# A change to a kernel

A Trainium2 kernel in raw Bass. Each change is traced through the code before it is run; then its result is given, and at the end why.

## The inputs

From the reference program:

~~~python
kernel_name = 'mk_xattn_ffn_d2_seqx_r4_a445f1'
~~~

The reference program's inputs, by name, type and shape:

~~~text
x: float32 [16, 128, 256]
ctx_1024: float32 [16, 128, 256]
mask_BxS2_if1: int32 [16, 128]
L0_xattn_igate_w: float32 [8, 768]
L0_xattn_igate_b: float32 [8]
L0_xattn_fgate_w: float32 [8, 768]
L0_xattn_fgate_b: float32 [8]
L0_xattn_ln_scale: float32 [256]
L0_ffn_w_gate: int32 [768, 256]
L0_ffn_w_up: int32 [768, 256]
L0_ffn_w_down: int32 [256, 768]
L1_xattn_W: float32 [256, 256]
L1_xattn_diagonal: float32 [256]
L1_ffn_w1_w: float32 [1024, 256]
L1_ffn_w1_s: float32 [1024]
L1_ffn_w2_w: float32 [1024, 256]
L1_ffn_w2_s: float32 [1024]
L1_ffn_h1_w: float32 [1024, 1024]
L1_ffn_h1_s: float32 [1024]
L1_ffn_h2_w: float32 [1024, 1024]
L1_ffn_h2_s: float32 [1024]
L1_ffn_w3_w: float32 [256, 1024]
L1_ffn_w3_s: float32 [256]
~~~

## The kernel

This version passes the check below. Parts that the changes do not touch are left out, as marked.

~~~python
from contextlib import ExitStack
import concourse.bass as bass
from concourse import mybir
from concourse.alu_op_type import AluOpType as ALU
ACT = mybir.ActivationFunctionType
F32 = mybir.dt.float32
F32R = mybir.dt.float32r
BF16 = mybir.dt.bfloat16
I32 = mybir.dt.int32
U16 = mybir.dt.uint16
AX = mybir.AxisListType
P = 128
NB, S, D = 16, 128, 256
NH, DH = 8, 32
KD = D // P
Q = 4
G = NB // Q
GT = Q * S
HB = 768
MB = HB // P
HD = 1024
MD = HD // P
VW = DH + 1
PVW = 3 * VW
UN = 2 * Q
RA = 3 + 3 * Q
MOVES = 16 * 6
MASKED = 1e30
BIG = 3e38
SCALE_B = 1.0 / 127.0
RS_DH = float(DH) ** -0.5
NEG = -10000.0
EXP_ONLY, EXP_AND_LN, SILU = 0, 6, 18
EPS = 1e-6
CONSTS = 16 * 10
NRAW = 2 * G
W_ALL = 2 * KD * HD + MD * D + 2 * MD * HD
SEC_W1, SEC_W2 = 0, KD * HD
SEC_W3 = 2 * KD * HD
SEC_H1 = SEC_W3 + MD * D
SEC_H2 = SEC_H1 + MD * HD
FLAG_BUFS = 4
FLAG_ITEMS = G * FLAG_BUFS
FLAG_W = W_ALL // FLAG_ITEMS
RING = 2
ITEMS_G = 3 * MD + 2
ROW = 4 * P
class Chain:
    def __init__(self, eng, sem, per, index):
        self.eng, self.sem, self.per, self.base, self.n = eng, sem, per, index * per, 0
    def step(self, ins):
        ins.then_inc(self.sem, 1)
        self.n += 1
    def settle(self):
        self.eng.wait_ge(self.sem, self.base + self.n)
    def settle_apart(self):
        self.settle()
        self.eng.sem_inc(self.sem, 1)
        self.n += 1
    def start_apart(self):
        self.eng.sem_inc(self.sem, 1)
        self.n += 1
    def end(self):
        assert self.n == self.per, (self.n, self.per)
def two_layers(nc, x_in, ctx_in, ctxT_in, mask_in, gw_in, gb_in, lns_in, l0gu_in, l0d_in, xaw_in, diag_in,
               w_all_in, s_cols_in, s3_in, ident_in, tri_in, ones_rows_in, out):
    es = ExitStack()
    base = [(nc.sbuf_base + ROW - 1) // ROW * ROW]
    sizes = {F32: 4, F32R: 4, I32: 4, BF16: 2, U16: 2}
    def place(at, name, shape, dt):
        n = sizes[dt]
        for d in shape[1:]:
            n *= d
        t = nc.alloc_sbuf_tensor_at(name, shape, dt, offset=at[0])
        at[0] += (n + 31) // 32 * 32
        return t
    def sem(name):
        return es.enter_context(nc.semaphore(name))
    with es:
        x = place(base, "x", [P, NB, D], F32)
        w1 = place(base, "w1", [P, KD, HD], F32R)
        w2 = place(base, "w2", [P, KD, HD], F32R)
        w3 = place(base, "w3", [P, MD, D], F32R)
        ring_at = [base[0] - 3 * KD * HD * 4]
        rawgu = place([ring_at[0]], "rawgu", [P, 2, KD, HB], F32)
        looked = place([ring_at[0]], "looked", [P, FLAG_BUFS, FLAG_W], F32)
        assert FLAG_BUFS * FLAG_W <= 3 * KD * HD
        ring = place(ring_at, "ring", [P, RING, MD, P], F32)
        rawd_at = [ring_at[0] + 2 * KD * HB * 4 - RING * MD * P * 4]
        rawd = place(rawd_at, "rawd", [P, 2, MB // 2, D], F32)
        rawx = place(rawd_at, "rawx", [P, KD, D], F32)
        CtB = place(rawd_at, "CtB", [P, 2, Q, S], F32)
        assert rawd_at[0] <= base[0]
        xT = place(base, "xT", [P, 2, 2, KD, GT], F32R)
        xn = place(base, "xn", [P, Q, D], F32)
        stage_at = [base[0]]
        stage = place(base, "stage", [P, 2, HD], F32)
        kstC = place([stage_at[0]], "kstC", [P, 2, KD, GT], F32)
        silD = place(stage_at, "silD", [P, 2, GT], F32)
        h32 = place(stage_at, "h32", [P, 2, GT], F32)
        xaw = place(base, "xaw", [P, 2, KD, D], F32R)
        idf = place(base, "idf", [P, P], F32)
        idb = place(base, "idb", [P, P], BF16)
# ... lines 104 to 117 left out
        facc = place(base, "facc", [P, 2 * G + FLAG_ITEMS], F32)
# ... lines 119 to 128 left out
        smx = place(base, "smx", [P, Q], F32)
        nmx = place(base, "nmx", [P, Q], F32)
        rsm = place(base, "rsm", [P, Q], F32)
        rrs = place(base, "rrs", [P, Q], F32)
        work = (base[0] + ROW - 1) // ROW * ROW
        r1 = [work]
        l0 = place(r1, "l0", [P, 2, 2, KD, HB], F32R)
        l0d = place(r1, "l0d", [P, 2, MB, D], F32R)
        kT = place(r1, "kT", [P, 2, 2, KD, GT], F32R)
        V = place(r1, "V", [P, 2, Q, NH + 2, VW], F32)
        c1 = [work]
        qr = place(c1, "qr", [P, KD, GT], F32)
        kr = place(c1, "kr", [P, KD, GT], F32)
        mf = place(c1, "mf", [P, Q, S], F32)
        sc = place(c1, "sc", [P, Q, S], F32)
        al = place(c1, "al", [P, Q, S], F32)
        alT = place(c1, "alT", [P, Q, S], F32)
        assert c1[0] <= work + 36 * 1024
        d1 = [work]
        hA = place(d1, "hA", [P, 2, MD, GT], F32R)
# ... lines 149 to 164 left out
        NR = NH * Q
# ... lines 166 to 173 left out
        Z = place(a3, "Z", [NR, 2, S], F32)
# ... lines 175 to 177 left out
        ET = place(a3, "ET", [P, 2, NR], F32)
        hm = place(a3, "hm", [P, 2, NH, DH], F32)
        assert a3[0] <= nc.sbuf_usable_end, a3[0]
        b3 = [r2b[0]]
        hB = place(b3, "hB", [P, 2, MB, GT], F32R)
        silB = place(b3, "silB", [P, 2, GT], F32)
        hfB = place(b3, "hfB", [P, 2, GT], F32)
        assert b3[0] <= nc.sbuf_usable_end, b3[0]
        ps = es.enter_context(nc.psum_tensor("ps", [P, 8, GT], F32))
        TR, EX, QK, PV = 0, 2, 4, 6
        GB, UB, OB = 2, 4, 6
        PJ, SCB, ATB = 2, 4, 5
        names = """x_first x_second x_rest ident_ld gw_ld consts mask_ld mask_free hi_ld
            raw_seen gw_lo gw_cast const_set mv_ready rstd_ready xn_ready tr_done xhi_done xlo_done x_free
            khi_done klo_done gate_done gate_copied gate_moved ab_ready ln_ready ncs_ready er_ready z_ready
            z_moved er_turned et_ready expo_done d_ready qk_done c_ready pv_done pv_used hstat_ready hrs_ready
            flag_used flag_sums flag_tot flag_ready l0_lo gu_done silu_ready hf_ready hhi_ready hlo_ready
            down_done xA_done xB_done kr_done qr_done krc_done qrc_done sc_done sm_ready al_ready at_done at_ready
            av_done xC_done d_pre d_sil d_h32 d_hi d_lo d_act d_out xD_done
            idb_ready dh_own ot_ready dve_prep dve_a2 dve_unit dve_b centred dve_d pool_own act_own out_done pe_own w_ld h1_ld h2_ld""".split()
        s = {n: sem(n) for n in names}
        qb_ld = [sem(f"qb_ld{i}") for i in range(2)]
        flag_ld = [sem(f"flag_ld{i}") for i in range(FLAG_BUFS)]
        ring_ld = [sem(f"ring_ld{i}") for i in range(RING)]
        ctxT_ld = [sem(f"ctxT_ld{i}") for i in range(2)]
        v_ld = [sem(f"v_ld{i}") for i in range(2)]
        Cts = (Ct, CtB)
        def tr_bank(c):
            return ps[:, TR + c, :]
        def move_rows(sp, u):
            for part in range(3):
                sp.dma_start(Rr[part:part + 1, u, :, :, :, :], zp[:, part, 0, :]).then_inc(s["z_moved"], 16)
                sp.dma_start(Lr[3 + part * Q:3 + part * Q + Q, u, :, :, :], zp[:, part, 1, :])\
                    .then_inc(s["z_moved"], 16)
        block = es.enter_context(nc.Block())
        @block.sync
        def _(sp):
# ... lines 215 to 229 left out
            sp.dma_start(kstA[:, :, :], ctxT_in[:, :, GT:2 * GT]).then_inc(ctxT_ld[1], 16)
            sp.wait_ge(s["const_set"], 3)
            def values(g, u):
                for q in range(Q):
                    sp.dma_start(V[:, u, q, 0:NH, 0:DH],
                                 ctx_in[Q * g + q].rearrange("t (h d) -> t h d", d=DH)).then_inc(v_ld[u], 16)
            def queries_in(g, u, q):
                if q == 0:
                    sp.wait_ge(s["xlo_done"], KD * (g + 1))
                    sp.wait_ge(s["xhi_done"], KD * (g + 1))
                sp.wait_ge(s["qk_done"], UN * g + 2 * q + 2)
                for j in range(Q):
                    sp.dma_start(Qb[DH * j:DH * j + DH, q % 2, :, :, j, :].bitcast(F32),
                                 xT[DH * j:DH * j + DH, u, :, :, q * S:(q + 1) * S].bitcast(F32))\
                        .then_inc(qb_ld[q % 2], 16)
            def gates_in(g):
                sp.wait_ge(s["gate_copied"], g + 1)
                sp.dma_start(gi[:, :], gsb[0:NH, :].rearrange("h (q t) -> h q t", q=Q)).then_inc(s["gate_moved"], 16)
                sp.dma_start(gf[:, :], gsb[NH:2 * NH, :].rearrange("h (q t) -> h q t", q=Q))\
                    .then_inc(s["gate_moved"], 16)
            def lead_in(g, u):
                values(g, u)
                queries_in(g, u, 0)
                sp.wait_ge(s["z_ready"], g + 1)
                move_rows(sp, u)
                queries_in(g, u, 1)
# ... lines 256 to 281 left out
                sp.dma_start(kstC[:, u, :, :], ctxT_in[:, :, u * GT:(u + 1) * GT]).then_inc(ctxT_ld[u], 16)
            sp.wait_ge(s["flag_sums"], 1)
            sp.wait_ge(s["pv_done"], NB + 2)
            with sp.Fori(0, G) as g:
                for m in range(FLAG_BUFS):
                    sp.wait_ge(s["flag_used"], FLAG_BUFS * g + m + 1)
                    sp.dma_start(looked[:, m, :], w_all_in[:, bass.ds((FLAG_BUFS * g + m) * FLAG_W, FLAG_W)])\
                        .then_inc(flag_ld[m], 16)
            with sp.Fori(0, 2) as i:
                for u in range(2):
                    g = 2 * i + u
                    gn = g + 1 if u == 0 else G // 2
                    sp.wait_ge(s["av_done"], Q * g + Q)
# ... lines 295 to 311 left out
                    def block_in(dst, src):
                        nonlocal n
                        if n < RING:
                            sp.wait_ge(s["d_out"], Q * g + 1)
                        else:
                            sp.wait_ge(s["d_pre"], 3 * MD * g + n - RING + 1)
                        sp.dma_start(dst, src).then_inc(ring_ld[n % RING], 16)
                        n += 1
# ... lines 320 to 330 left out
        def _(pool):
            own = [0]
            def step(ins):
                ins.then_inc(s["pool_own"], 1)
                own[0] += 1
            def settle():
                pool.wait_ge(s["pool_own"], own[0])
            step(nc.gpsimd.memset(mhalf[:, :], -0.5))
            step(nc.gpsimd.memset(gw[:, :, :, :].bitcast(F32), 0.0))
            nc.gpsimd.memset(Qb[:, 0, :, :, :, :].bitcast(F32), 0.0).then_inc(s["const_set"], 1)
            pool.wait_ge(s["gw_ld"], 16)
            step(nc.gpsimd.tensor_tensor(gsum[:, :, :], graw[:, KD:2 * KD, :], graw[:, 2 * KD:3 * KD, :], ALU.add))
            settle()
            def inv_root(n):
                pool.wait_ge(s["mv_ready"], n + 1)
                nc.gpsimd.tensor_tensor(rstd[:, :], ve[:, :], mhalf[:, :], ALU.pow).then_inc(s["rstd_ready"], 1)
            inv_root(0)
            W = 2 * NH
# ... lines 349 to 351 left out
            nc.gpsimd.tensor_tensor(gw[:, 1, 0:KD, 0:W], graw[:, 0:KD, :], gw[:, 0, 0:KD, 0:W], ALU.subtract)\
                .then_inc(s["gw_lo"], 1)
            nc.gpsimd.tensor_tensor(gw[:, 1, KD:2 * KD, 0:W], gsum[:, :, :], gw[:, 0, KD:2 * KD, 0:W], ALU.subtract)\
                .then_inc(s["gw_lo"], 1)
            def k_lo(n, kst, u):
                pool.wait_ge(s["khi_done"], n + 1)
                nc.gpsimd.tensor_tensor(kT[:, u, 1, :, :], kst, kT[:, u, 0, :, :], ALU.subtract)\
                    .then_inc(s["klo_done"], 1)
            k_lo(0, kstA[:, :, :], 0)
            nc.gpsimd.memset(V[:, :, :, :, :], 1.0).then_inc(s["const_set"], 1)
            inv_root(1)
            k_lo(1, kstA[:, :, :], 1)
            pool.wait_ge(s["z_moved"], MOVES)
            def pieces(i, u):
                gu = (slice(None), bass.ds(i, 1), u)
                pool.dma_start(l0[:, 0, bass.ds(i, 1), u, :], l0gu_in[gu]).then_inc(s["hi_ld"], 16)
                pool.dma_start(rawgu[:, bass.ds(i, 1), u, :], l0gu_in[gu]).then_inc(s["hi_ld"], 16)
                if u == 0:
                    pool.dma_start(xaw[:, 0, bass.ds(i, 1), :], xaw_in[:, bass.ds(i, 1), :]).then_inc(s["hi_ld"], 16)
                    pool.dma_start(rawx[:, bass.ds(i, 1), :], xaw_in[:, bass.ds(i, 1), :]).then_inc(s["hi_ld"], 16)
                else:
                    m = bass.ds(i * (MB // 2), MB // 2)
                    pool.dma_start(l0d[:, 0, m, :], l0d_in[:, m, :]).then_inc(s["hi_ld"], 16)
                    pool.dma_start(rawd[:, bass.ds(i, 1), :, :].rearrange("p a m w -> p (a m) w"), l0d_in[:, m, :])\
                        .then_inc(s["hi_ld"], 16)
            pieces(0, 0)
            def lows(i, u):
                nc.gpsimd.tensor_tensor(l0[:, 1, bass.ds(i, 1), u, :], rawgu[:, bass.ds(i, 1), u, :],
                                        l0[:, 0, bass.ds(i, 1), u, :], ALU.subtract).then_inc(s["l0_lo"], 1)
                if u == 0:
                    nc.gpsimd.tensor_tensor(xaw[:, 1, bass.ds(i, 1), :], rawx[:, bass.ds(i, 1), :],
                                            xaw[:, 0, bass.ds(i, 1), :], ALU.subtract).then_inc(s["l0_lo"], 1)
                else:
                    m = bass.ds(i * (MB // 2), MB // 2)
                    nc.gpsimd.tensor_tensor(l0d[:, 1, m, :], rawd[:, bass.ds(i, 1), :, :],
                                            l0d[:, 0, m, :], ALU.subtract).then_inc(s["l0_lo"], 1)
            def h_root(b, par):
                pool.wait_ge(s["hstat_ready"], b + 1)
                nc.gpsimd.tensor_tensor(hrs[:, par:par + 1], hve[:, par:par + 1], mhalf[:, 0:1], ALU.pow)\
                    .then_inc(s["hrs_ready"], 1)
            with pool.Fori(0, 2) as i:
                for u in range(2):
# ... lines 394 to 403 left out
                    h_root(Q * g, 0)
                    if u == 0:
                        inv_root(g + 2)
                    else:
                        with pool.If(i < 1):
                            inv_root(3)
                    pool.wait_ge(s["hi_ld"], 64 * (g + 1))
                    lows(i, u)
                    h_root(Q * g + 1, 1)
                    if u == 0:
                        pieces(i, 1)
                    else:
                        with pool.If(i < 1):
                            pieces(1, 0)
# ... lines 418 to 423 left out
            for k in range(MD):
                pool.dma_start(h1[:, k, :], w_all_in[:, SEC_H1 + k * HD:SEC_H1 + (k + 1) * HD])\
                    .then_inc(s["h1_ld"], 16)
            with pool.Fori(0, G) as g:
                inv_root(g + G + 2)
            pool.wait_ge(s["flag_sums"], 2)
            pool.dma_start(w1[:, :, :], w_all_in[:, SEC_W1:SEC_W2].rearrange("p (k f) -> p k f", k=KD))\
                .then_inc(s["w_ld"], 16)
            pool.dma_start(w2[:, :, :], w_all_in[:, SEC_W2:SEC_W3].rearrange("p (k f) -> p k f", k=KD))\
                .then_inc(s["w_ld"], 16)
            pool.dma_start(w3[:, :, :], w_all_in[:, SEC_W3:SEC_H1].rearrange("p (k f) -> p k f", k=MD))\
                .then_inc(s["w_ld"], 16)
            pool.wait_ge(s["down_done"], Q * G)
            with pool.Fori(0, 2) as i:
                for u in range(2):
                    g = 2 * i + u
                    for c in range(MD // G):
                        k = g * (MD // G) + c
                        pool.dma_start(h2[:, bass.ds(k, 1), :], w_all_in[:, bass.ds(k * HD + SEC_H2, HD)])\
                            .then_inc(s["h2_ld"], 16)
                    if u == 0:
# ... lines 445 to 464 left out
        def _(pe):
# ... lines 466 to 469 left out
            pe.sem_inc(s["d_out"], 1)
            def turn_x(n, first=False):
                pe.wait_ge(s["xn_ready"], n + 1)
                if not first:
                    pe.wait_ge(s["xlo_done"], KD * n)
                for c in range(KD):
                    for q in range(Q):
                        last = nc.tensor.transpose(ps[:, TR + c, q * S:(q + 1) * S], xn[:, q, c * P:(c + 1) * P],
                                                   idf[:, :])
                last.then_inc(s["tr_done"], 1)
            def three(o, lhs, rhs, first, last, weight_moves=False):
                mm(o, lhs(0), rhs(0), start=first, stop=False)
                mm(o, lhs(0), rhs(1), start=False, stop=False)
                return mm(o, lhs(1), rhs(0), start=False, stop=last)
            def two(o, lhs, rhs, first, last, weight_moves=False):
                mm(o, lhs(0), rhs(0), start=first, stop=False)
                if weight_moves:
                    return mm(o, lhs(1), rhs(0), start=False, stop=last)
                return mm(o, lhs(0), rhs(1), start=False, stop=last)
            def gates(g, u, ctx_first=False):
                bank = ps[:, QK, :] if ctx_first else tr_bank(0)
                chunks = list(range(2 * KD))
                if ctx_first:
                    chunks = chunks[KD:] + chunks[:KD]
                for n, c in enumerate(chunks):
                    if c == 0:
                        pe.wait_ge(s["xlo_done"], KD * (g + 1))
                    if c == KD:
                        pe.wait_ge(s["klo_done"], g + 1)
                    src = (lambda p, c=c: xT[:, u, p, c, :]) if c < KD else (lambda p, c=c: kT[:, u, p, c - KD, :])
                    last = three(bank, lambda p, c=c: gw[:, p, c, :], src, n == 0, n == 2 * KD - 1)
                last.then_inc(s["gate_done"], 1)
            def turn_e(g):
                pe.wait_ge(s["er_ready"], g + 1)
                pe.sem_inc(s["pe_own"], 1)
                nc.tensor.transpose(ps[:, TR + 1, 0:NR], Er[:, :], idf[0:NR, 0:NR]).then_inc(s["er_turned"], 1)
            def expo(g, u, k):
                q, quad = k // 2, k % 2
                n = UN * g + k
                if k == 0:
                    pe.wait_ge(s["z_moved"], MOVES * (g + 1))
                pe.wait_ge(s["d_ready"], n + 1)
                mm(ps[:, EX + quad, :], Lr[:, u, quad, q, :], Rr[:, u, :, quad, q, :],
                   start=True, stop=False)
                mm(ps[:, EX + quad, :], idb[:, :], tri[:, :, :], start=False, stop=True)\
                    .then_inc(s["expo_done"], 1)
            def qk(g, u, k):
                q, quad = k // 2, k % 2
                n = UN * g + k
                if quad == 0:
                    pe.wait_ge(qb_ld[q % 2], 64 * (2 * g + q // 2 + 1))
                pe.wait_ge(s["c_ready"], n + 1)
                three(ps[:, QK + quad, :], lambda p: kT[:, u, p, quad, q * S:(q + 1) * S],
                      lambda p: Qb[:, q % 2, p, quad, :, :], True, True).then_inc(s["qk_done"], 1)
            def pv(b, par, nth, q):
                if q == 0:
                    pe.wait_ge(v_ld[par], 16 * Q * nth)
                pe.wait_ge(s["pv_used"], b + 1)
                for quad in range(2):
                    pe.wait_ge(s["c_ready"], 2 * b + quad + 3)
                    for j in range(Q):
                        h = Q * quad + j
                        last = mm(ps[:, PV + quad, j * PVW:(j + 1) * PVW], Cts[q % 2][:, quad, j, :],
                                  V[:, par, q, h:h + 3, :], start=True, stop=True)
                last.then_inc(s["pv_done"], 1)
            pe.wait_ge(s["ident_ld"], 16)
            turn_x(0, True)
            pe.wait_ge(s["gw_lo"], 2)
            pe.wait_ge(s["idb_ready"], 1)
            gates(0, 0, ctx_first=True)
            turn_x(1)
            pe.wait_ge(s["gate_copied"], 1)
            pe.wait_ge(s["consts"], CONSTS)
            pe.wait_ge(s["xlo_done"], 2 * KD)
            turn_e(0)
            with pe.Fori(0, 2) as i:
# ... lines 546 to 564 left out
                    def ahead():
                        pe.wait_ge(s["gate_copied"], gn + 1)
                        pe.wait_ge(s["et_ready"], gn + 1)
                        turn_x(g + 2 if u == 0 else 3)
                    if u == 0:
                        ahead()
                    else:
                        more(ahead)
            pe.wait_ge(s["flag_sums"], 1)
            pe.wait_ge(s["d_ready"], UN * G + 2)
            mm(ps[0:1, EX, 0:1], fsum[:, 0:1], onec[:, :], start=True, stop=True).then_inc(s["flag_tot"], 1)
            pv(NB - 1, 1, 2, Q - 1)
            pe.wait_ge(s["l0_lo"], NRAW)
            pe.wait_ge(s["c_ready"], UN * G + 2)
            pe.wait_ge(s["flag_ready"], 1)
            flag_reg = pe.value_load(fint[0:1, 0:1])
            def stage_b(general):
                by = three if general else two
                with pe.Fori(0, 2) as i:
                    for u in range(2):
                        g = 2 * i + u
                        gn = g + 1 if u == 0 else G // 2
                        pe.wait_ge(s["xlo_done"], KD * (G + g + 1))
                        for m in range(MB):
                            n = MB * g + m
                            for a, (bank, used) in enumerate(((GB, "silu_ready"), (UB, "hf_ready"))):
                                pe.wait_ge(s[used], n + 1)
                                for c in range(KD):
                                    last = by(ps[:, bank + m % 2, :],
                                                 lambda p: l0[:, p, a, c, m * P:(m + 1) * P],
                                                 lambda p: xT[:, u, p, c, :], c == 0, c == KD - 1)
                            last.then_inc(s["gu_done"], 1)
                        turn_x(G + g + 1)
                        def down(q, ks):
                            for k in ks:
                                if q == 0:
                                    pe.wait_ge(s["hlo_ready"], MB * g + k + 3)
                                last = by(ps[:, OB + q % 2, 0:D], lambda p: hB[:, p, k, q * S:(q + 1) * S],
                                          lambda p: l0d[:, p, k, :], k == 0, k == MB - 1, weight_moves=True)
                            if k == MB - 1:
                                last.then_inc(s["down_done"], 1)
                        pe.wait_ge(s["pv_used"], NB + 1)
                        for q in range(2):
                            pe.wait_ge(s["xB_done"], Q * g + q + 1)
                            down(q, range(MB - 2))
                        for k in (MB - 2, MB - 1):
                            for q in range(2):
                                down(q, (k,))
                        for q in range(2, Q):
                            pe.wait_ge(s["xB_done"], Q * g + q + 1)
                            down(q, range(MB))
# ... lines 616 to 620 left out
            def keys(g, u):
                pe.wait_ge(s["klo_done"], G + g + 1)
                for m in range(KD):
                    pe.wait_ge(s["qrc_done"], KD * g + m + 1)
                    for c in range(KD):
                        last = three(ps[:, PJ + m, :], lambda p: xaw[:, p, c, m * P:(m + 1) * P],
                                     lambda p: kT[:, u, p, c, :], c == 0, c == KD - 1)
                    last.then_inc(s["kr_done"], 1)
            def queries(g, u):
                pe.wait_ge(s["xlo_done"], KD * (2 * G + g + 1))
                for m in range(KD):
                    pe.wait_ge(s["krc_done"], KD * g + m + 1)
                    for c in range(KD):
                        last = three(ps[:, PJ + m, :], lambda p: xaw[:, p, c, m * P:(m + 1) * P],
                                     lambda p: xT[:, u, p, c, :], c == 0, c == KD - 1)
                    last.then_inc(s["qr_done"], 1)
            pe.wait_ge(s["flag_sums"], 2)
            mm(ps[0:1, OB, 0:1], fsum[:, 1:2], onec[:, :], start=True, stop=True).then_inc(s["flag_tot"], 1)
            keys(0, 0)
            queries(0, 0)
            pe.wait_ge(s["flag_ready"], 2)
            flag_reg = pe.value_load(fint[0:1, 1:2])
            with pe.Fori(0, 2) as i:
                for u in range(2):
# ... lines 645 to 665 left out
                    for q in range(Q):
                        mm(ps[:, OB + q // 2, (q % 2) * D:(q % 2 + 1) * D].rearrange("p (h d) -> p h d", d=DH),
                           alT[:, q, :], V[:, u, q, 0:NH, 0:DH], start=True, stop=True).then_inc(s["av_done"], 1)
            pe.wait_ge(s["w_ld"], 48)
            pe.wait_ge(s["h1_ld"], 16 * MD)
            pe.wait_ge(s["h2_ld"], 16 * MD)
            def wide(o, lhs, rhs, k, n_k, general):
                for p in range(2):
                    a, b = lhs(k, p), rhs(k, p)
                    if general:
                        a, b = a.bitcast(F32), b.bitcast(F32)
                    last = mm(o, a, b, start=(k == 0 and p == 0), stop=(k == n_k - 1 and p == 1))
                return last
            def stage_d(general):
                with pe.Fori(0, 2) as i:
                    for u in range(2):
# ... lines 682 to 685 left out
                        def block_wait():
                            if general:
                                pe.wait_ge(ring_ld[item % RING], 16 * ((ITEMS_G // RING) * g + item // RING + 1))
                        def block_free(last, name):
                            nonlocal item
                            last.then_inc(s[name], 1)
                            item += 1
                        pe.wait_ge(s["xlo_done"], KD * (3 * G + g + 1))
                        for m in range(MD):
                            block_wait()
# ... lines 696 to 753 left out
        def _(act):
            fn = nc.scalar.activation
            act.sem_inc(s["flag_used"], FLAG_BUFS)
# ... lines 757 to 759 left out
            def x_hi(n, par):
                for c in range(KD):
                    act.wait_ge(s["tr_done"], n + 1)
                    fn(xT[:, par, 0, c, :], tr_bank(c), ACT.Copy).then_inc(s["xhi_done"], 1)
            def k_hi(nth, kst, par):
                act.wait_ge(ctxT_ld[par], 16 * nth)
                fn(kT[:, par, 0, :, :], kst, ACT.Copy).then_inc(s["khi_done"], 1)
            def gate_copy(g, bank=TR):
                act.wait_ge(s["gate_done"], g + 1)
                fn(gsb[:, :], ps[0:2 * NH, bank, :], ACT.Copy).then_inc(s["gate_copied"], 1)
            def log_part(g):
                act.wait_ge(s["ab_ready"], g + 1)
                fn(fl[:, :], fab[:, :], ACT.Exp, scale=-1.0).then_inc(s["act_own"], 1)
                act.wait_ge(s["act_own"], g + 1)
                fn(fl[:, :], fl[:, :], ACT.Ln, bias=1.0).then_inc(s["ln_ready"], 1)
            def floor_part(g):
                act.wait_ge(s["ncs_ready"], g + 1)
                fn(Er[:, :], Er[:, :], ACT.Exp).then_inc(s["er_ready"], 1)
            def low_sum(view, to, name):
                low = view.bitcast(U16).rearrange("p (w a) -> p w a", a=2)[:, :, 0:1]
                fn(view.rearrange("p (w a) -> p w a", a=1), low, ACT.Copy, accum_out=to).then_inc(s[name], 1)
            def table_set(n):
                nc.scalar.add_instruction(mybir.InstLoadActFuncSet(name=nc.get_next_instruction_name(),
                                                                   engine=mybir.EngineType.Activation,
                                                                   act_func_set_id=n))
            table_set(EXP_AND_LN)
            k_hi(1, kstA[:, :, :], 0)
# ... lines 787 to 792 left out
            with act.Fori(0, 2) as i:
                for u in range(2):
# ... lines 795 to 797 left out
                    for k in range(UN):
# ... lines 799 to 811 left out
                            more(lambda: gate_copy(gn))
                        if k == 3:
                            more(lambda: log_part(gn))
                        if k == 4:
                            more(lambda: floor_part(gn))
                        if k == UN - 1:
                            act.wait_ge(s["l0_lo"], 2 * g + 2)
                            low_sum(rawgu[:, bass.ds(i, 1), u, :].rearrange("p a w -> p (a w)"),
                                    facc[:, bass.ds(2 * g, 1)], "raw_seen")
                            if u == 1:
                                low_sum(rawd[:, bass.ds(i, 1), :, :].rearrange("p a m w -> p (a m w)"),
                                        facc[:, bass.ds(2 * g + 1, 1)], "raw_seen")
                            if u == 0:
                                x_hi(g + 2, u)
                            else:
                                more(lambda: x_hi(3, u))
            act.wait_ge(s["raw_seen"], G + G // 2)
            fn(facc[:, 0:2 * G], facc[:, 0:2 * G], ACT.Copy, accum_out=fsum[:, 0:1]).then_inc(s["flag_sums"], 1)
            act.wait_ge(s["qk_done"], UN * G + 4)
            for u in range(2):
                k_hi(3, kstC[:, u, :, :], u)
            table_set(SILU)
            act.wait_ge(s["xA_done"], NB)
            def look(g, m):
                act.wait_ge(flag_ld[m], 16 * (g + 1))
                low_sum(looked[:, m, :], facc[:, bass.ds(FLAG_BUFS * g + m + 2 * G, 1)], "flag_used")
            with act.Fori(0, 2) as i:
                for u in range(2):
                    g = 2 * i + u
                    gn = g + 1 if u == 0 else G // 2
                    for m in range(MB + 1):
                        n = MB * g + m
                        if m < MB:
                            act.wait_ge(s["gu_done"], n + 1)
                            act.wait_ge(s["hf_ready"], n + 1)
                            fn(silB[:, m % 2, :], ps[:, GB + m % 2, :], ACT.Silu, scale=SCALE_B)\
                                .then_inc(s["silu_ready"], 1)
                        if m:
                            act.wait_ge(s["hf_ready"], n + 2)
                            fn(hB[:, 0, m - 1, :], hfB[:, (m - 1) % 2, :], ACT.Copy).then_inc(s["hhi_ready"], 1)
                        if m in (1, 3):
                            look(g, m // 2)
                    x_hi(G + g + 1, 1 - u)
                    look(g, 2)
                    look(g, 3)
            act.wait_ge(s["flag_used"], FLAG_ITEMS + FLAG_BUFS)
            fn(facc[:, 2 * G:], facc[:, 2 * G:], ACT.Copy, accum_out=fsum[:, 1:2]).then_inc(s["flag_sums"], 1)
            def relu_keys(g):
                for m in range(KD):
                    act.wait_ge(s["kr_done"], KD * g + m + 1)
                    fn(kr[:, m, :], ps[:, PJ + m, :], ACT.Relu).then_inc(s["krc_done"], 1)
            table_set(EXP_ONLY)
            act.wait_ge(s["down_done"], NB)
            relu_keys(0)
            with act.Fori(0, 2) as i:
# ... lines 867 to 880 left out
            with act.Fori(0, 2) as i:
                for u in range(2):
# ... lines 883 to 886 left out
                    for m in range(MD + 1):
# ... lines 888 to 892 left out
                        if m:
                            act.wait_ge(s["d_h32"], MD * g + m + 2)
                            fn(dst[:, 0, m - 1, :], h32[:, (m - 1) % 2, :], ACT.Copy).then_inc(s["d_hi"], 1)
                    for idx in range(MD, 3 * MD):
                        m, L = idx % MD, idx // MD
# ... lines 898 to 908 left out
        def _(dve):
# ... lines 910 to 923 left out
            def x_stats(n, b0):
                ch = Chain(dve, s["dve_prep"], 2 * Q + 1, n)
                for q in range(Q):
                    ch.step(v.bn_stats(st6[:, q, :], x[:, b0 + q, :]))
                ch.settle_apart()
                for q in range(Q):
                    ch.step(v.bn_aggr(mv[:, q, :], st6[:, q, :]))
                ch.settle()
                ch.end()
                v.tensor_scalar(ve[:, :], mv[:, :, 1], 1e-5, None, ALU.add).then_inc(s["mv_ready"], 1)
            def x_norm(n, b0):
                dve.wait_ge(s["rstd_ready"], n + 1)
                for q in range(Q):
                    last = v.tensor_scalar(xn[:, q, :], x[:, b0 + q, :], mv[:, q, 0:1], rstd[:, q:q + 1],
                                           ALU.subtract, ALU.mult)
                last.then_inc(s["xn_ready"], 1)
            def x_lo(n, par):
                for c in range(KD):
                    dve.wait_ge(s["xhi_done"], KD * n + c + 1)
                    v.tensor_tensor(xT[:, par, 1, c, :], tr_bank(c), xT[:, par, 0, c, :], ALU.subtract)\
                        .then_inc(s["xlo_done"], 1)
            A2 = 9
            def gate_a(g):
                dve.wait_ge(s["gate_moved"], 32 * (g + 1))
                ch = Chain(dve, s["dve_a2"], A2, g)
                ch.step(v.tensor_scalar(fmn[:, :], gf[:, :], gb[:, 1:2], None, ALU.add))
                ch.settle()
                v.scalar_tensor_tensor(out=fab[:, :], in0=fmn[:, :], scalar=-1.0, in1=fmn[:, :], op0=ALU.mult,
                                       op1=ALU.max).then_inc(s["ab_ready"], 1)
                return ch
            def gate_b(g, ch):
# ... lines 955 to 967 left out
                ch.settle()
                v.tensor_tensor(Er[:, :], Z[:, 0, :], cs[:, :], ALU.subtract).then_inc(s["ncs_ready"], 1)
            def gate_c(g, ch):
                ch.step(v.tensor_copy(zp[:, 0, :, :], Z[:, :, :]))
                ch.settle()
                ch.step(v.tensor_tensor(zr[:, :, :], Z[:, :, :], zp[:, 0, :, :], ALU.subtract))
                ch.settle()
                ch.step(v.tensor_copy(zp[:, 1, :, :], zr[:, :, :]))
                ch.settle()
                v.tensor_tensor(zp[:, 2, :, :], zr[:, :, :], zp[:, 1, :, :], ALU.subtract).then_inc(s["z_ready"], 1)
                ch.end()
            def floor_copy(g, par):
                dve.wait_ge(s["er_turned"], g + 1)
                v.tensor_scalar(ET[:, par, :], ps[:, TR + 1, 0:NR], EPS, None, ALU.add).then_inc(s["et_ready"], 1)
            def weigh(g, k):
                n, q, quad = UN * g + k, k // 2, k % 2
                dve.wait_ge(s["d_ready"], n + 3)
                dve.wait_ge(s["qk_done"], n + 5)
                dve.wait_ge(s["pv_done"], Q * g + q + 1)
                v.scalar_tensor_tensor(out=Cts[q % 2][:, quad, :, :].rearrange("p j t -> p (j t)"),
                                       in0=ps[:, QK + quad, :], scalar=RS_DH,
                                       in1=Dt[:, quad, :, :].rearrange("p j t -> p (j t)"),
                                       op0=ALU.mult, op1=ALU.mult).then_inc(s["c_ready"], 1)
            def centre(b, par):
                h = hm[:, par, :, :].rearrange("p h d -> p (h d)")
                dve.wait_ge(s["hrs_ready"], b + 1)
                v.scalar_tensor_tensor(out=h, in0=h, scalar=hmv[:, par, 0:1], in1=lns[:, :],
                                       op0=ALU.subtract, op1=ALU.mult).then_inc(s["centred"], 1)
            def add_on(b, par):
                dve.wait_ge(s["centred"], b + 1)
                v.scalar_tensor_tensor(out=x[:, b, :], in0=hm[:, par, :, :].rearrange("p h d -> p (h d)"),
                                       scalar=hrs[:, par:par + 1], in1=x[:, b, :],
                                       op0=ALU.mult, op1=ALU.add).then_inc(s["xA_done"], 1)
            def head_norm(b, q):
                centre(b, q % 2)
                add_on(b, q % 2)
            def finish(b, par, q, norm=False):
                if norm:
                    centre(b - 1, (q - 1) % 2)
# ... lines 1007 to 1034 left out
            v.memset(facc[:, :], 0.0)
            v.memset(Qb[:, 1, :, :, :, :].bitcast(F32), 0.0).then_inc(s["const_set"], 1)
            dve.wait_ge(s["x_first"], 16)
            x_stats(0, 0)
# ... lines 1039 to 1065 left out
                            def close():
                                finish(last, 1 - u, Q - 1, norm=True)
# ... lines 1068 to 1093 left out
            dve.wait_ge(s["flag_tot"], 1)
            v.tensor_scalar(fint[:, 0:1], ps[0:1, EX, 0:1], 0.0, None, ALU.is_gt).then_inc(s["flag_ready"], 1)
            finish(NB - 1, 1, Q - 1, norm=True)
            head_norm(NB - 1, Q - 1)
            dve.wait_ge(s["xA_done"], NB)
            with dve.Fori(0, 2) as i:
                for u in range(2):
# ... lines 1101 to 1105 left out
                    for m in range(MB + 1):
# ... lines 1107 to 1115 left out
                        if m:
                            dve.wait_ge(s["hhi_ready"], n)
                            v.tensor_tensor(hB[:, 1, m - 1, :], hfB[:, (m - 1) % 2, :], hB[:, 0, m - 1, :],
                                            ALU.subtract).then_inc(s["hlo_ready"], 1)
                    for q in range(Q):
                        if q == 2:
                            x_lo(G + g + 1, 1 - u)
                        dve.wait_ge(s["down_done"], Q * g + q + 1)
                        b = Q * g + q
                        v.scalar_tensor_tensor(out=x[:, b, :], in0=ps[:, OB + q % 2, 0:D], scalar=SCALE_B,
# ... lines 1126 to 1129 left out
            def scale_queries(g):
                for m in range(KD):
                    dve.wait_ge(s["qr_done"], KD * g + m + 1)
                    v.tensor_scalar(qr[:, m, :], ps[:, PJ + m, :], 0.0, diag[:, m:m + 1], ALU.max, ALU.mult)\
                        .then_inc(s["qrc_done"], 1)
            dve.wait_ge(s["flag_tot"], 2)
            v.tensor_scalar(fint[:, 1:2], ps[0:1, OB, 0:1], 0.0, None, ALU.is_gt).then_inc(s["flag_ready"], 1)
            scale_queries(0)
            with dve.Fori(0, 2) as i:
                for u in range(2):
# ... lines 1140 to 1151 left out
                    ch.settle()
                    v.tensor_scalar(nmx[:, :], smx[:, :], -1.0, None, ALU.mult).then_inc(s["sm_ready"], 1)
                    x_lo(2 * G + g + 1, 1 - u)
                    if u == 0:
# ... lines 1156 to 1178 left out
            with dve.Fori(0, 2) as i:
                for u in range(2):
# ... lines 1181 to 1184 left out
                    for m in range(MD + 1):
# ... lines 1186 to 1191 left out
                        if m:
                            dve.wait_ge(s["d_hi"], MD * g + m)
                            v.tensor_tensor(dst[:, 1, m - 1, :], h32[:, (m - 1) % 2, :], dst[:, 0, m - 1, :],
                                            ALU.subtract).then_inc(s["d_lo"], 1)
                    for idx in range(MD, 3 * MD):
                        m, L = idx % MD, idx // MD
# ... lines 1198 to 1220 left out
def if_later(eng, i, f):
    with eng.If(i > 0):
        f()
def if_more(eng, i, f):
    with eng.If(i < 1):
        f()
def kernel(x, ctx_1024, mask_BxS2_if1, L0_xattn_igate_w, L0_xattn_igate_b, L0_xattn_fgate_w, L0_xattn_fgate_b,
# ... lines 1228 to 1233 left out
    def rows(w):
        t = np.asarray(w).T
        return np.ascontiguousarray(t.reshape(t.shape[0] // P, P, t.shape[1]).transpose(1, 0, 2))
    def cols(v):
        return np.asarray(v).reshape(-1, P).T
# ... lines 1239 to 1277 left out
    args = {k: nc.dram_tensor(k, a.shape, mybir.dt.from_np(a.dtype), kind="ExternalInput").ap()
            for k, a in arrays.items()}
    args["out"] = nc.dram_tensor("out", (NB, S, D), F32, kind="ExternalOutput").ap()
# ... lines 1281 to 1284 left out
~~~

## The check

Each version is built for the chip and then run in the instruction-level simulator with its race detector on. The run must end, and the outputs must be finite and agree with the reference within bounds. A version can fail by a data race, a semaphore race, a deadlock, NaN or inf, wrong values, a read of memory that it has not written, or a refusal by the build. The simulator fills memory that was never written with NaN and refuses most reads of bytes that still belong to an earlier tile.

## Change 1, to the kernel above

~~~diff
--- before.py
+++ after.py
@@ -33,7 +33,6 @@
 EXP_ONLY, EXP_AND_LN, SILU = 0, 6, 18
 EPS = 1e-6
 CONSTS = 16 * 10
-NRAW = 2 * G
 W_ALL = 2 * KD * HD + MD * D + 2 * MD * HD
 SEC_W1, SEC_W2 = 0, KD * HD
 SEC_W3 = 2 * KD * HD
@@ -83,14 +82,13 @@
         w3 = place(base, "w3", [P, MD, D], F32R)
         ring_at = [base[0] - 3 * KD * HD * 4]
         rawgu = place([ring_at[0]], "rawgu", [P, 2, KD, HB], F32)
-        looked = place([ring_at[0]], "looked", [P, FLAG_BUFS, FLAG_W], F32)
-        assert FLAG_BUFS * FLAG_W <= 3 * KD * HD
         ring = place(ring_at, "ring", [P, RING, MD, P], F32)
         rawd_at = [ring_at[0] + 2 * KD * HB * 4 - RING * MD * P * 4]
         rawd = place(rawd_at, "rawd", [P, 2, MB // 2, D], F32)
         rawx = place(rawd_at, "rawx", [P, KD, D], F32)
         CtB = place(rawd_at, "CtB", [P, 2, Q, S], F32)
         assert rawd_at[0] <= base[0]
+        w_end = base[0]
         xT = place(base, "xT", [P, 2, 2, KD, GT], F32R)
         xn = place(base, "xn", [P, Q, D], F32)
         stage_at = [base[0]]
@@ -132,8 +130,14 @@
         rrs = place(base, "rrs", [P, Q], F32)
         work = (base[0] + ROW - 1) // ROW * ROW
         r1 = [work]
-        l0 = place(r1, "l0", [P, 2, 2, KD, HB], F32R)
-        l0d = place(r1, "l0d", [P, 2, MB, D], F32R)
+        l0 = place(r1, "l0", [P, 2, KD, HB], F32R)
+        l0d = place(r1, "l0d", [P, MB, D], F32R)
+        lows_at = [r1[0]]
+        unused = place([r1[0]], "unused", [P, 2 * HB], F32)
+        looked = [place(lows_at, f"looked{m}", [P, FLAG_W], F32) for m in range(FLAG_BUFS - 1)]
+        looked.append(place([w_end - 6 * HD], f"looked{FLAG_BUFS - 1}", [P, FLAG_W], F32))
+        r1[0] += (2 * KD * HB + MB * D) * 4
+        assert lows_at[0] <= r1[0] and FLAG_W * 4 <= 6 * HD
         kT = place(r1, "kT", [P, 2, 2, KD, GT], F32R)
         V = place(r1, "V", [P, 2, Q, NH + 2, VW], F32)
         c1 = [work]
@@ -285,7 +289,7 @@
             with sp.Fori(0, G) as g:
                 for m in range(FLAG_BUFS):
                     sp.wait_ge(s["flag_used"], FLAG_BUFS * g + m + 1)
-                    sp.dma_start(looked[:, m, :], w_all_in[:, bass.ds((FLAG_BUFS * g + m) * FLAG_W, FLAG_W)])\
+                    sp.dma_start(looked[m][:, :], w_all_in[:, bass.ds((FLAG_BUFS * g + m) * FLAG_W, FLAG_W)])\
                         .then_inc(flag_ld[m], 16)
             with sp.Fori(0, 2) as i:
                 for u in range(2):
@@ -364,27 +368,20 @@
             pool.wait_ge(s["z_moved"], MOVES)
             def pieces(i, u):
                 gu = (slice(None), bass.ds(i, 1), u)
-                pool.dma_start(l0[:, 0, bass.ds(i, 1), u, :], l0gu_in[gu]).then_inc(s["hi_ld"], 16)
+                pool.dma_start(l0[:, bass.ds(i, 1), u, :], l0gu_in[gu]).then_inc(s["hi_ld"], 16)
                 pool.dma_start(rawgu[:, bass.ds(i, 1), u, :], l0gu_in[gu]).then_inc(s["hi_ld"], 16)
                 if u == 0:
                     pool.dma_start(xaw[:, 0, bass.ds(i, 1), :], xaw_in[:, bass.ds(i, 1), :]).then_inc(s["hi_ld"], 16)
                     pool.dma_start(rawx[:, bass.ds(i, 1), :], xaw_in[:, bass.ds(i, 1), :]).then_inc(s["hi_ld"], 16)
                 else:
                     m = bass.ds(i * (MB // 2), MB // 2)
-                    pool.dma_start(l0d[:, 0, m, :], l0d_in[:, m, :]).then_inc(s["hi_ld"], 16)
+                    pool.dma_start(l0d[:, m, :], l0d_in[:, m, :]).then_inc(s["hi_ld"], 16)
                     pool.dma_start(rawd[:, bass.ds(i, 1), :, :].rearrange("p a m w -> p (a m) w"), l0d_in[:, m, :])\
                         .then_inc(s["hi_ld"], 16)
             pieces(0, 0)
-            def lows(i, u):
-                nc.gpsimd.tensor_tensor(l0[:, 1, bass.ds(i, 1), u, :], rawgu[:, bass.ds(i, 1), u, :],
-                                        l0[:, 0, bass.ds(i, 1), u, :], ALU.subtract).then_inc(s["l0_lo"], 1)
-                if u == 0:
-                    nc.gpsimd.tensor_tensor(xaw[:, 1, bass.ds(i, 1), :], rawx[:, bass.ds(i, 1), :],
-                                            xaw[:, 0, bass.ds(i, 1), :], ALU.subtract).then_inc(s["l0_lo"], 1)
-                else:
-                    m = bass.ds(i * (MB // 2), MB // 2)
-                    nc.gpsimd.tensor_tensor(l0d[:, 1, m, :], rawd[:, bass.ds(i, 1), :, :],
-                                            l0d[:, 0, m, :], ALU.subtract).then_inc(s["l0_lo"], 1)
+            def lows(i):
+                nc.gpsimd.tensor_tensor(xaw[:, 1, bass.ds(i, 1), :], rawx[:, bass.ds(i, 1), :],
+                                        xaw[:, 0, bass.ds(i, 1), :], ALU.subtract).then_inc(s["l0_lo"], 1)
             def h_root(b, par):
                 pool.wait_ge(s["hstat_ready"], b + 1)
                 nc.gpsimd.tensor_tensor(hrs[:, par:par + 1], hve[:, par:par + 1], mhalf[:, 0:1], ALU.pow)\
@@ -407,8 +404,9 @@
                     else:
                         with pool.If(i < 1):
                             inv_root(3)
-                    pool.wait_ge(s["hi_ld"], 64 * (g + 1))
-                    lows(i, u)
+                    if u == 0:
+                        pool.wait_ge(s["hi_ld"], 64 * (g + 1))
+                        lows(i)
                     h_root(Q * g + 1, 1)
                     if u == 0:
                         pieces(i, 1)
@@ -427,13 +425,13 @@
             with pool.Fori(0, G) as g:
                 inv_root(g + G + 2)
             pool.wait_ge(s["flag_sums"], 2)
+            pool.wait_ge(s["down_done"], Q * G)
             pool.dma_start(w1[:, :, :], w_all_in[:, SEC_W1:SEC_W2].rearrange("p (k f) -> p k f", k=KD))\
                 .then_inc(s["w_ld"], 16)
             pool.dma_start(w2[:, :, :], w_all_in[:, SEC_W2:SEC_W3].rearrange("p (k f) -> p k f", k=KD))\
                 .then_inc(s["w_ld"], 16)
             pool.dma_start(w3[:, :, :], w_all_in[:, SEC_W3:SEC_H1].rearrange("p (k f) -> p k f", k=MD))\
                 .then_inc(s["w_ld"], 16)
-            pool.wait_ge(s["down_done"], Q * G)
             with pool.Fori(0, 2) as i:
                 for u in range(2):
                     g = 2 * i + u
@@ -481,11 +479,9 @@
                 mm(o, lhs(0), rhs(0), start=first, stop=False)
                 mm(o, lhs(0), rhs(1), start=False, stop=False)
                 return mm(o, lhs(1), rhs(0), start=False, stop=last)
-            def two(o, lhs, rhs, first, last, weight_moves=False):
+            def both(o, lhs, rhs, first, last):
                 mm(o, lhs(0), rhs(0), start=first, stop=False)
-                if weight_moves:
-                    return mm(o, lhs(1), rhs(0), start=False, stop=last)
-                return mm(o, lhs(0), rhs(1), start=False, stop=last)
+                return mm(o, lhs(1), rhs(1), start=False, stop=last)
             def gates(g, u, ctx_first=False):
                 bank = ps[:, QK, :] if ctx_first else tr_bank(0)
                 chunks = list(range(2 * KD))
@@ -574,12 +570,18 @@
             pe.wait_ge(s["d_ready"], UN * G + 2)
             mm(ps[0:1, EX, 0:1], fsum[:, 0:1], onec[:, :], start=True, stop=True).then_inc(s["flag_tot"], 1)
             pv(NB - 1, 1, 2, Q - 1)
-            pe.wait_ge(s["l0_lo"], NRAW)
+            pe.wait_ge(s["hi_ld"], 64 * G)
             pe.wait_ge(s["c_ready"], UN * G + 2)
             pe.wait_ge(s["flag_ready"], 1)
             flag_reg = pe.value_load(fint[0:1, 0:1])
             def stage_b(general):
-                by = three if general else two
+                def up_w(a, c, m):
+                    at = slice(m * P, (m + 1) * P)
+                    return rawgu[:, a, c, at] if general else l0[:, a, c, at]
+                def down_w(k):
+                    return rawd[:, k // (MB // 2), k % (MB // 2), :] if general else l0d[:, k, :]
+                def seen(view):
+                    return view.bitcast(F32) if general else view
                 with pe.Fori(0, 2) as i:
                     for u in range(2):
                         g = 2 * i + u
@@ -590,17 +592,17 @@
                             for a, (bank, used) in enumerate(((GB, "silu_ready"), (UB, "hf_ready"))):
                                 pe.wait_ge(s[used], n + 1)
                                 for c in range(KD):
-                                    last = by(ps[:, bank + m % 2, :],
-                                                 lambda p: l0[:, p, a, c, m * P:(m + 1) * P],
-                                                 lambda p: xT[:, u, p, c, :], c == 0, c == KD - 1)
+                                    last = both(ps[:, bank + m % 2, :], lambda p: up_w(a, c, m),
+                                                lambda p: seen(xT[:, u, p, c, :]), c == 0, c == KD - 1)
                             last.then_inc(s["gu_done"], 1)
                         turn_x(G + g + 1)
                         def down(q, ks):
                             for k in ks:
                                 if q == 0:
                                     pe.wait_ge(s["hlo_ready"], MB * g + k + 3)
-                                last = by(ps[:, OB + q % 2, 0:D], lambda p: hB[:, p, k, q * S:(q + 1) * S],
-                                          lambda p: l0d[:, p, k, :], k == 0, k == MB - 1, weight_moves=True)
+                                last = both(ps[:, OB + q % 2, 0:D],
+                                            lambda p: seen(hB[:, p, k, q * S:(q + 1) * S]),
+                                            lambda p: down_w(k), k == 0, k == MB - 1)
                             if k == MB - 1:
                                 last.then_inc(s["down_done"], 1)
                         pe.wait_ge(s["pv_used"], NB + 1)
@@ -634,6 +636,7 @@
                         last = three(ps[:, PJ + m, :], lambda p: xaw[:, p, c, m * P:(m + 1) * P],
                                      lambda p: xT[:, u, p, c, :], c == 0, c == KD - 1)
                     last.then_inc(s["qr_done"], 1)
+            pe.wait_ge(s["l0_lo"], KD)
             pe.wait_ge(s["flag_sums"], 2)
             mm(ps[0:1, OB, 0:1], fsum[:, 1:2], onec[:, :], start=True, stop=True).then_inc(s["flag_tot"], 1)
             keys(0, 0)
@@ -775,9 +778,9 @@
             def floor_part(g):
                 act.wait_ge(s["ncs_ready"], g + 1)
                 fn(Er[:, :], Er[:, :], ACT.Exp).then_inc(s["er_ready"], 1)
-            def low_sum(view, to, name):
+            def low_sum(view, to, name, over=None):
                 low = view.bitcast(U16).rearrange("p (w a) -> p w a", a=2)[:, :, 0:1]
-                fn(view.rearrange("p (w a) -> p w a", a=1), low, ACT.Copy, accum_out=to).then_inc(s[name], 1)
+                fn((view if over is None else over).rearrange("p (w a) -> p w a", a=1), low, ACT.Copy, accum_out=to).then_inc(s[name], 1)
             def table_set(n):
                 nc.scalar.add_instruction(mybir.InstLoadActFuncSet(name=nc.get_next_instruction_name(),
                                                                    engine=mybir.EngineType.Activation,
@@ -815,12 +818,12 @@
                         if k == 4:
                             more(lambda: floor_part(gn))
                         if k == UN - 1:
-                            act.wait_ge(s["l0_lo"], 2 * g + 2)
+                            act.wait_ge(s["hi_ld"], 64 * (g + 1))
                             low_sum(rawgu[:, bass.ds(i, 1), u, :].rearrange("p a w -> p (a w)"),
-                                    facc[:, bass.ds(2 * g, 1)], "raw_seen")
+                                    facc[:, bass.ds(2 * g, 1)], "raw_seen", unused[:, 0:HB])
                             if u == 1:
                                 low_sum(rawd[:, bass.ds(i, 1), :, :].rearrange("p a m w -> p (a m w)"),
-                                        facc[:, bass.ds(2 * g + 1, 1)], "raw_seen")
+                                        facc[:, bass.ds(2 * g + 1, 1)], "raw_seen", unused[:, HB:2 * HB])
                             if u == 0:
                                 x_hi(g + 2, u)
                             else:
@@ -834,7 +837,7 @@
             act.wait_ge(s["xA_done"], NB)
             def look(g, m):
                 act.wait_ge(flag_ld[m], 16 * (g + 1))
-                low_sum(looked[:, m, :], facc[:, bass.ds(FLAG_BUFS * g + m + 2 * G, 1)], "flag_used")
+                low_sum(looked[m][:, :], facc[:, bass.ds(FLAG_BUFS * g + m + 2 * G, 1)], "flag_used")
             with act.Fori(0, 2) as i:
                 for u in range(2):
                     g = 2 * i + u
~~~

### Trace

1. Hunks in order.
 - `NRAW` is dropped.
 - `looked` becomes four tensors. `w_end` marks the end of `w3`.
 - `l0` and `l0d` lose their low halves, and `unused` and `looked0..2` sit in the freed bytes. `looked3` sits at `w_end - 6 * HD`.
 - SP writes `looked[m]`.
 - Pool: `pieces` targets the new shapes, and `lows(i)` handles only `xaw`. The wait on `hi_ld` and the call to `lows` now happen only for `u == 0`.
 - Pool: the `down_done` wait moves ahead of the w1/w2/w3 loads.
 - PE: `two` becomes `both`. PE waits on `hi_ld` for 64*G and stage B picks raw or rounded weights. `l0_lo` for KD is awaited before `keys`.
 - ACT: `low_sum` gains `over`, the wait moves from `l0_lo` to `hi_ld`, and the output goes to `unused`.

2. Bytes of the work region. `l0` is 2*2*768*4 = 12288 and `l0d` is 6*256*4 = 6144, so `r1` stands at 18432. `W_ALL` = 4096+2048+16384 = 22528, so `FLAG_W` = 1408, which is 5632 bytes. Three of them take 16896, within the 18432 added. `r1` ends at 36864, where the old pair (24576+12288) ended, so `kT` and `V` do not move. `c1` takes 8192+8192 = 16384 and stays below `looked0`. Both assertions hold, since 5632 <= 6144.

3. Where does `looked3` fall? Relative to w1's start, `rawgu` is 0..12288, `rawd` 12288..18432, `rawx` 18432..20480 and `CtB` 20480..24576. `looked3` covers 18432..24064, so it spares `rawgu` and `rawd`, which general stage B now reads, and overlaps `rawx` and `CtB`. The last reader of `CtB` is `pv(NB - 1, 1, 2, Q - 1)`. `weigh` waits for `Q * g + q + 1` with two buffers, so `pv_done` starts at 2, and SP's `pv_done` wait for NB + 2 covers that reader.

4. Is the read of `rawx` by `lows(1)` still before that DMA, now that `raw_seen` no longer follows `l0_lo`? Pool issues `lows(1)` at g=2 and then `h_root(9, 1)`, which increments `hrs_ready`. Each Q7 core takes its share of one instruction before the next, so completion of the root covers the subtraction. DVE's `centre` waits on `hrs_ready`, later `weigh` calls feed `c_ready`, then `pv` and `pv_done`. The chain reaches SP.

5. `unused` spans 18432..24576, over `looked0` and the start of `looked1`. Both views are 768 wide: `rawgu[i,u]` is HB and the `rawd` half is 3*256. ACT writes it as scratch and nothing reads it. SP's looks wait on `flag_sums` 1, which follows `raw_seen` for G + G//2 = 6, matching 4 + 2 increments. No access collides.

6. Arithmetic and operands of `both`. For the up product, w meets x high and then x low. For the down product, h high and low both meet w. `seen` bitcasts to F32 beside `rawgu`/`rawd`, and F32R meets F32R otherwise. `rawgu[:, a, c, at]` matches the `(i, u)` written by `pieces`. `rawd[:, k // 3, k % 3, :]` matches the halves of `l0d`. Values agree with the earlier intent.

7. Totals: `lows` runs for i=0 and i=1, so `l0_lo` reaches 2 = KD. Four calls of `pieces` give 4*4*16 = 256 = 64*G. The w loads now wait for `down_done` 16, which stage B supplies with no need of those loads. PE reads of `rawgu`/`rawd` therefore finish before w1 and w2 are written, and no cycle appears.

8. The removed wait on Pool deserves running by hand. All of `pieces` increments the one semaphore `hi_ld`.
 - Before the loop: `pieces(0, 0)`, up to 64 issued.
 - g=0: `pool.wait_ge(s["hi_ld"], 64 * (g + 1))` with 64, then `pieces(0, 1)`; up to 128 issued.
 - g=1: u is 1, so no wait. `h_root(5, 1)`, then under `pool.If(i < 1)` `pieces(1, 0)`; up to 192 issued.
 - g=2: wait for 192, `lows(1)`, then `pieces(1, 1)`; up to 256 issued.
 At g=1 the old code held Pool until 128 before issuing `pieces(1, 0)`.

9. Who waits for 128? ACT at g=1, k=7: `act.wait_ge(s["hi_ld"], 64 * (g + 1))`. By then `pieces(1, 0)` can be in flight beside `pieces(0, 1)`. Could something else complete `pieces(0, 1)` first? Pool at g=1 waits through `h_root` on `hstat_ready` and `inv_root` on `mv_ready`, neither of which is fed by those loads in the printed lines. ACT's earlier wait was for 64 only. Lines 394 to 403 are not shown and nothing is assumed of them.

10. Does one issuing queue order them? These are SWDGE transfers. The Trainium skill's DMA page says that two DMAs in flight sharing a semaphore let the later one's early completions fill the count, and that one queue does not order completions. So 128 can be made of the first 64, part of `pieces(0, 1)` and part of `pieces(1, 0)`. ACT would then read `rawgu[:, 0, 1, :]` or `rawd[:, 0]` before its bytes land. The wait is ambiguous among increments.

11. The other `hi_ld` waits. ACT's 64: `pieces(0, 1)` is issued only after Pool saw 64, so it is sound. ACT's 192: `pieces(1, 1)` is issued only after Pool saw 192. PE's 256 is the full total. Only the 128 wait is exposed.

12. Weighing: layout, values and counts close. The fault is at g=1, where increments from `pieces(1, 0)` are unordered with ACT's wait for 128. It is a structural semaphore ambiguity independent of timing, and the possible early read of `rawgu`/`rawd` is its consequence. The forecast is that the detector reports a semaphore race on `hi_ld`, with a data race as the lesser alternative.

Verdict before the run: it fails with a semaphore race (chance of passing: 8 in 100).

### Result

The version failed with a semaphore race.

~~~text
SemaphoreRace: Pool (I-733) increments semaphore 108:hi_ld from 128 to 144 and is not ordered after Activation (I-7716)'s wait for it >= 128, which can be met by Pool (I-683) (incremented it to 80), Pool (I-686) (incremented it to 96), Pool (I-695) (incremented it to 112), Pool (I-702) (incremented it to 128) and also by Pool (I-686) (incremented it to 96), Pool (I-695) (incremented it to 112), Pool (I-702) (incremented it to 128) and this update: on hardware the wait may pass after either.
~~~

## Trying a fix

Steps 8 to 12 found it. I-683, I-686, I-695 and I-702 (80 to 128) are `pieces(0, 1)`; I-733 (128 to 144) starts `pieces(1, 0)`; I-7716 is ACT's wait at g=1. Pool must again see 128 before issuing I-733, so its wait leaves the `if`.

~~~diff
--- before.py
+++ after.py
@@ -405,6 +405,6 @@
                         with pool.If(i < 1):
                             inv_root(3)
+                    pool.wait_ge(s["hi_ld"], 64 * (g + 1))
                     if u == 0:
-                        pool.wait_ge(s["hi_ld"], 64 * (g + 1))
                         lows(i)
                     h_root(Q * g + 1, 1)
~~~

Pool then waits for 64, 128, 192 and 256, each equal to what it has issued, so every later increment follows those that ACT's wait counts. No deadlock appears: the loads need nothing after these waits. `lows` still runs twice, so `l0_lo` still reaches KD. The remaining risk is a hidden data race, chiefly `looked3` over `rawx`, whose ordering rests on the long chain of step 4. Chance of passing: 87 in 100.

The patched version passed the check.

The run confirms, in the simulator, that restoring Pool's wait cures the race; the patched version was not run on a chip. It gives up issuing `pieces(1, 0)` while `pieces(0, 1)` is in flight. The fault needs only the restored wait at g=1; the one for 256 at g=3 precedes no further `pieces`.

## Why change 1 failed

The deciding rule is the detector's: on a DMA semaphore, an increment that a wait did not count must be ordered after that wait, or after the increments that the wait counted. The load that begins `pieces(1, 0)` was ordered after neither.

Before the change Pool waited at every g before issuing more, and Activation waited on `l0_lo`, which `lows` raised after Pool's wait. A chip could be harmed, since `low_sum` may read raw weights before they land (not run).

The trace in hindsight. The forecast was right, by the right cause. Step 8 decided it by running Pool at g=1, and step 10 gave the mixture of increments that the message spells out. The recount holds: 4*4*16 = 256 for the `hi_ld` total, 18432 + 16896 = 35328 within 36864, and 4 + 2 = 6 for `raw_seen`.

Step 3's starting value of 2 for `pv_done` is inferred, since no printed line sets it. Step 9 leaves lines 394 to 403 open; the message shows that nothing there gave the order that was missing.

The patched version's pass bears out, in the simulator, the layout, `looked3` over `rawx` and `CtB`, the `unused` scratch and the operands of `both` in whichever form of stage B the run took. It keeps the waits for 64, 192 and 256 on `hi_ld` that step 11 calls sound, and none was reported.

To carry over. When a change removes or narrows a wait on a DMA semaphore shared by successive batches, check for each remaining waiter that the next batch's increments are ordered after that waiter's wait, or after all the increments that the wait counts.
